# A change to a kernel

A Trainium2 kernel in raw Bass. Each change is traced through the code before it is run; then its result is given, and at the end why.

## The inputs

From the reference program:

~~~python
kernel_name = 'mk_cond_resid_d2_seqx_r4_108ae1'
~~~

The reference program's inputs, by name, type and shape:

~~~text
x: float32 [8, 256, 1024]
condB_coeff: float32 [8]
itok_B_6_15: int32 [8]
mask_Bx4096x4096_ik1: int32 [8, 1024, 1024]
L0_cond_W: float32 [1024, 1024]
L0_cond_b: float32 [1024]
L1_cond_base_weight: float32 [1024, 1024]
L1_cond_base_bias: float32 [1024]
L1_cond_lora_A_w: float32 [32, 16, 1024]
L1_cond_lora_B_w: float32 [32, 1024, 16]
~~~

## The kernel

This version passes the check below. Parts that the changes do not touch are left out, as marked.

~~~python
from contextlib import ExitStack
import concourse.bass as bass
from concourse import mybir
F32 = mybir.dt.float32
F32R = mybir.dt.float32r
I32 = mybir.dt.int32
ALU = mybir.AluOpType
ACT = mybir.ActivationFunctionType
P = 128
Q = 32
HALF = 512
def two_layer_kernel(nc, x, coeff, ids, mask, W0, b0, W1, b1, lora_a, lora_b, out):
    NB, S, D = x.shape
    NL, R, _ = lora_a.shape
    KT = D // P
    TG = HALF // P
    ST = S // P
    NS = NB * KT
    MS = 4
    WS = 3
    W0S = 3
    W1S = 3
    assert (NB, S, D, R) == (8, 256, 1024, 16) and NB * R == P
    Z0, L1B, HB, TB = 0, 4, 6, (5, 7)
# ... lines 25 to 34 left out
    WR = R + D + R
    EDGES = (0, 352, 696, D + R)
    ZB = ((0, 2, 3), (1, 6, 7))
    number = {u[:3]: n for n, u in enumerate(units)}
    def w1_place(c):
        return c if c < 3 else (c - 3) % 2
    def w1_last(c):
        return c - 3 if c < 5 else c - 2
    def copied(u):
        return sum(v[0] == "w0" for v in units[:u + 1])
    def parted(u):
        return sum(v[0] in ("w1", "a", "b") for v in units[:u + 1])
    def x_split(b, g):
        return 4 + 2 * (b - 1) + 2 - g
    def first_split(st, g):
        return 2 * st + g + 1
    def first_lo_split(st, g):
        return 2 * g + st + 1
    def l1_bank(n):
        if n < KT:
            return TB[0] if n == 0 else L1B
        return L1B + n % 2
    def z_cut(b, j):
        g = j if b % 2 == 0 else 2 - j
        lo, hi = EDGES[g], EDGES[g + 1]
        if b % 2 == 0:
            skip = R if j == 0 else 0
            return slice(lo, hi), slice(skip, hi - lo), slice(lo + skip - R, hi - R), slice(0, R)
        end = hi - R if j == 0 else hi
        return slice(R + lo, R + hi), slice(0, end - lo), slice(lo, end), slice(hi - lo - R, hi - lo)
    def sums_before(b):
        return 4 + 6 * (b - 1) if b else 0
    def moves_before(b):
        return 2 + 3 * (b - 1) if b else 0
    def stores_before(b):
        return 2 + 3 * (b - 1) if b else 0
    LAST = ((0, 0), (1, 0), (0, 1), (0, 2), (1, 1), (1, 2))
    HELD = ((1, 1), (1, 2))
    def sum_at(b, t):
        return LAST[t] if b == NB - 1 else divmod(t, 3)
    def h_hi_before(b):
        return 3 + 2 * (b - 1) if b else 0
    with ExitStack() as ctx:
        def sb(name, shape, dt=F32):
            return ctx.enter_context(nc.sbuf_tensor(name, shape, dt))
        def sem(name):
            return ctx.enter_context(nc.semaphore(name))
        w0t = sb("w0t", [P, KT, KT, P])
        w1hi = sb("w1hi", [P, KT, WR], F32R)
        w1lo = sb("w1lo", [P, KT, WR], F32R)
        whi = sb("whi", [P, WS, KT, P], F32R)
        wlo = sb("wlo", [P, WS, KT, P], F32R)
        wm = sb("wm", [P, MS, D])
        xraw_at = nc.sbuf_base
        xraw = sb("xraw", [P, S // Q, S])
        xrows = nc.alloc_sbuf_tensor_at("xrows", [P, ST, D], F32, offset=xraw_at)
        xt_at = nc.sbuf_base
        xt = sb("xt", [P, TG, S])
        zeros = nc.alloc_sbuf_tensor_at("zeros", [P, HALF], F32R, offset=xt_at)
        xhl_at = nc.sbuf_base
        xhl = sb("xhl", [P, 2, KT, 2 * S], F32R)
        w0raw = nc.alloc_sbuf_tensor_at("w0raw", [P, W0S, D], F32, offset=xhl_at + KT * 2 * S * 4)
        bsort = nc.alloc_sbuf_tensor_at("bsort", [P, KT, P], F32, offset=xhl_at + KT * 2 * S * 4 + W0S * D * 4)
        yhl = sb("yhl", [P, 2, 2 * S], F32R)
        ysum_at = nc.sbuf_base
        ysum = sb("ysum", [P, 2, S])
        b0row = nc.alloc_sbuf_tensor_at("b0row", [KT, P], F32, offset=ysum_at)
        zst_at = nc.sbuf_base
        zst = sb("zst", [P, ST, D])
        w1raw = [nc.alloc_sbuf_tensor_at(f"w1raw{s}", [P, KT, P], F32, offset=zst_at + s * 4096 if s < 2 else xt_at) for s in range(W1S)]
        braw_at = nc.sbuf_base
        braw = sb("braw", [P, D])
        h_rows = nc.alloc_sbuf_tensor_at("h_rows", [Q, ST, P], F32, offset=braw_at)
        bt_at = nc.sbuf_base
        bt = sb("bt", [P, D], F32R)
        araw = nc.alloc_sbuf_tensor_at("araw", [P, D], F32, offset=bt_at)
        ht = sb("ht", [P, S], F32R)
        at = sb("at", [P, KT, 2 * P], F32R)
        bhl_at = nc.sbuf_base
        bhl = sb("bhl", [P, 2, D], F32R)
        b1raw = nc.alloc_sbuf_tensor_at("b1raw", [1, D], F32, offset=bhl_at)
        b1lo = nc.alloc_sbuf_tensor_at("b1lo", [1, D], F32R, offset=bhl_at)
        b1hi = nc.alloc_sbuf_tensor_at("b1hi", [1, D], F32R, offset=bhl_at + D * 4)
        ident = sb("ident", [P, P])
        b0col = sb("b0col", [P, KT])
# ... lines 120 to 124 left out
        ps = ctx.enter_context(nc.psum_tensor("ps", [P, 8, HALF], F32))
# ... lines 126 to 156 left out
        x_hi = sem("x_hi")
        x_lo = sem("x_lo")
        first_made = sem("first_made")
        first_hi = sem("first_hi")
        first_lo = sem("first_lo")
        w_made = sem("w_made")
        w_hi = sem("w_hi")
        w_lo = sem("w_lo")
        l1_done = sem("l1_done")
        y_half = sem("y_half")
        y_made = sem("y_made")
        y_hi = sem("y_hi")
        y_lo = sem("y_lo")
        l2_done = sem("l2_done")
# ... lines 171 to 180 left out
        def part_views(u, part):
            kind, c, h, bank = units[u]
            src = ps[:, bank, :]
            if kind == "w1":
                return (w1hi, w1lo)[part][:, c, R + h * HALF:R + (h + 1) * HALF], src
            if kind == "a":
                dst = at[:, 4 * h:4 * h + 4, :].rearrange("p k (b two r) -> p k b two r", b=NB, two=2)
                return dst[:, :, :, part, :], src.rearrange("p (k b r) -> p k b r", k=4, b=NB)
            dst = bhl[:, part, :].rearrange("p (m o) -> p o m", o=KT)[:, 4 * h:4 * h + 4, :]
            return dst, src.rearrange("p (o m) -> p o m", o=4)
        @block.sync
        def _(sp):
            def load_mask(n):
                b, c = divmod(n, KT)
                s = n % MS
                if n >= MS:
                    sp.wait_ge(w_lo, n - MS + 1)
                src = mask[b].rearrange("(p k) o -> p k o", k=KT)[:, :, c * P:(c + 1) * P]
                dst = wm[:, s, :].bitcast(I32).rearrange("p (k o) -> p k o", k=KT)
                sp.dma_start(dst, src).then_inc(mask_in[s], 16)
            def load_x(b):
                if b == 1:
                    sp.wait_ge(unit_turned, number["x", 1, 1] + 1)
                else:
                    sp.wait_ge(x_turned, 2 * (b - 1))
                for r in range(S // Q):
                    src = x[b, r * Q:(r + 1) * Q, :].rearrange("q (a f) -> a q f", f=S)
                    sp.dma_start(xraw[:, r, :], src).then_inc(x_in, 16)
            def load_rows(st):
                sp.dma_start(xrows[:, st, :], x[0, st * P:(st + 1) * P, :]).then_inc(rows_in[st], 16)
            def load_b0():
                sp.dma_start(b0row[:, :], b0.rearrange("(c p) -> c p", p=P)).then_inc(b0_in, 16)
            def load_b1():
                sp.dma_start(b1raw[:, :], b1.rearrange("(e o) -> e o", e=1)).then_inc(b1_in, 16)
            def load_w0(c):
                s = c % W0S
                if c >= W0S:
                    sp.wait_ge(unit_turned, number["w0", c - W0S, 1] + 1)
                sp.dma_start(w0raw[:, s, :], W0[c * P:(c + 1) * P, :]).then_inc(w0_in[c], 16)
            def load_w1(c):
                if c == 2:
                    sp.wait_ge(unit_turned, number["w0", 1, 0] + 1)
                elif c > 2:
                    sp.wait_ge(unit_turned, number["w1", w1_last(c), 1] + 1)
                src = W1.rearrange("(m p) k -> p m k", p=P)[:, :, c * P:(c + 1) * P]
                sp.dma_start(w1raw[w1_place(c)][:, :, :], src).then_inc(w1_in[c], 16)
            def read_names(adapters):
                return [sp.value_load(id_row[0:1, e:e + 1], min_val=0, max_val=NL - 1) for e in adapters]
            def load_a(adapters):
                for e in adapters:
                    src = lora_a[bass.ds(names[e], 1)].rearrange("e r d -> (e r) d")
                    sp.dma_start(araw[e * R:(e + 1) * R, :], src).then_inc(a_in, 16)
            def load_b(adapters):
                for e in adapters:
                    src = lora_b[bass.ds(names[e], 1)].rearrange("e (p o) r -> (e p) (o r)", p=P)
                    sp.dma_start(braw[:, e * P:(e + 1) * P], src).then_inc(b_in, 16)
            def move_bias():
                sp.wait_ge(consts_set, 3)
                sp.wait_ge(bias_hi, 1)
                sp.dma_start(bt[80:81, :].bitcast(F32), b1hi[:, :].bitcast(F32)).then_inc(bias_moved, 16)
                sp.wait_ge(bias_lo, 1)
                sp.dma_start(bt[81:82, :].bitcast(F32), b1lo[:, :].bitcast(F32)).then_inc(bias_moved, 16)
            def load_bt(b):
                if b == 0:
                    sp.wait_ge(parts_lo, parted(number["b", 0, 1]))
                else:
                    sp.wait_ge(z_done, sums_before(b))
                rows = slice(b * R, (b + 1) * R)
                for r in range(0, 80, R):
                    sp.dma_start(bt[r:r + R, :].bitcast(F32), bhl[rows, 0, :].bitcast(F32)).then_inc(bt_in, 16)
                sp.dma_start(bt[96:96 + R, :].bitcast(F32), bhl[rows, 1, :].bitcast(F32)).then_inc(bt_in, 16)
            def store_z(b, q):
                st = q // 2 if b == 0 else q // 3
                if q % 2 == 0:
                    sp.wait_ge(z_moved_act, moves_before(b) + q // 2 + 1)
                else:
                    sp.wait_ge(z_moved_dve, moves_before(b) + q // 2 + 1)
                cols = slice(q % 2 * HALF, (q % 2 + 1) * HALF) if b == 0 else z_cut(b, q % 3)[2]
                sp.dma_start(out[b, st * P:(st + 1) * P, cols], zst[:, st, cols]).then_inc(z_stored[st], 16)
            def store_last(t):
                st, j = LAST[t]
                if t % 2 == 0 or t == 3:
                    sp.wait_ge(z_moved_act, moves_before(NB - 1) + (1 if t == 0 else 2))
                if t % 2 == 1:
                    sp.wait_ge(z_moved_dve, moves_before(NB - 1) + t // 2 + 1)
                cols = z_cut(NB - 1, j)[2]
                if t == 3:
                    other = z_cut(NB - 1, LAST[2][1])[2]
                    cols = slice(min(cols.start, other.start), max(cols.stop, other.stop))
                sp.dma_start(out[NB - 1, st * P:(st + 1) * P, cols], zst[:, st, cols]).then_inc(z_stored[st], 16)
# ... lines 271 to 326 left out
        def _(pool):
            def eye_w0(c):
                s = c % W0S
                pool.wait_ge(w0_in[c], 16)
                diag = w0raw[:, s, c * P:(c + 1) * P]
                nc.gpsimd.tensor_tensor(diag, diag, ident[:, :], ALU.add).then_inc(w0_eyed, 1)
            def eye_w1(c):
                pool.wait_ge(w1_in[c], 16)
                diag = w1raw[w1_place(c)][:, c, :]
                nc.gpsimd.tensor_tensor(diag, diag, ident[:, :], ALU.add).then_inc(w1_eyed, 1)
            def bias_parts():
                pool.wait_ge(b1_in, 16)
                nc.gpsimd.tensor_copy(b1hi[:, :], b1raw[:, :]).then_inc(bias_hi, 1)
                pool.wait_ge(bias_hi, 1)
                nc.gpsimd.tensor_tensor(b1lo[:, :], b1raw[:, :], b1hi[:, :].bitcast(F32), ALU.subtract).then_inc(bias_lo, 1)
            def clear_bt():
                pool.wait_ge(unit_turned, number["a", 0, 1] + 1)
                nc.gpsimd.memset(bt[:, :].bitcast(F32), 0.0).then_inc(consts_set, 1)
            def sort_b():
                pool.wait_ge(b_in, 16 * NB)
                nc.gpsimd.tensor_copy(bsort[:, :, :].rearrange("p o (b r) -> p o b r", b=NB),
                                      braw[:, :].rearrange("p (b o r) -> p o b r", b=NB, o=KT)).then_inc(b_sorted, 1)
            def place_a(b):
                if b == 1:
                    pool.wait_ge(parts_lo, parted(number["a", 0, 1]))
                elif b >= 3:
                    pool.wait_ge(l2_done, KT * (b - 1))
                slot = 0 if b % 2 == 0 else R + D
                for part, row in enumerate((w1hi, w1lo)):
                    nc.gpsimd.tensor_copy(row[:, :, slot:slot + R],
                                          at[:, :, (2 * b + part) * R:(2 * b + part + 1) * R].bitcast(F32)).then_inc(a_placed, 1)
            nc.gpsimd.memset(zeros[:, :].bitcast(F32), 0.0).then_inc(consts_set, 1)
            nc.gpsimd.memset(ht[:, :].bitcast(F32), 1.0).then_inc(consts_set, 1)
# ... lines 360 to 390 left out
        def _(act):
            def copy_w0(c, h):
                u = number["w0", c, h]
                act.wait_ge(unit_turned, u + 1)
                nc.scalar.activation(w0t[:, c, 4 * h:4 * h + 4, :],
                                     ps[:, units[u][3], :].rearrange("p (t o) -> p t o", t=TG),
                                     ACT.Copy).then_inc(w0_copied, 1)
            def split_hi(kind, c, h):
                u = number[kind, c, h]
                act.wait_ge(unit_turned, u + 1)
                if kind == "b":
                    act.wait_ge(bias_moved, 32)
                dst, src = part_views(u, 0)
                nc.scalar.activation(dst, src, ACT.Copy).then_inc(parts_hi, 1)
            def chunk_hi(n):
                act.wait_ge(w_made, n + 1)
                if n >= WS:
                    act.wait_ge(l1_done, n - WS + 1)
                b = n // KT
                nc.scalar.activation(whi[:, n % WS, :, :], wm[:, n % MS, :].rearrange("p (k o) -> p k o", k=KT),
                                     ACT.Identity, bias=cs_minus[:, b:b + 1]).then_inc(w_hi, 1)
            def half_chunk_hi(n, g):
                if g == 0:
                    act.wait_ge(first_made, n + 1)
                else:
                    act.wait_ge(w_made, n + 1)
                k = slice(g * TG, (g + 1) * TG)
                op = nc.scalar.activation(whi[:, n, k, :], wm[:, n, g * HALF:(g + 1) * HALF].rearrange("p (k o) -> p k o", k=TG),
                                          ACT.Identity, bias=cs_minus[:, 0:1])
                if g == 0:
                    op.then_inc(first_hi, 1)
                else:
                    op.then_inc(w_hi, 1)
            def rows_hi(b, g):
                act.wait_ge(x_turned, 2 * (b - 1) + 2 - g)
                if b == 1 and g == 1:
                    act.wait_ge(unit_turned, max(number["w0", 5, 1], number["b", 0, 1]) + 1)
                elif b == 1:
                    act.wait_ge(unit_turned, number["w0", KT - 1, 1] + 1)
                if b >= 2:
                    act.wait_ge(l1_done, KT * (b - 1))
                nc.scalar.activation(xhl[:, b % 2, g * TG:(g + 1) * TG, 0:S], xt[:, :, :], ACT.Copy).then_inc(x_hi, 1)
            def first_rows_hi(st, g):
                u = number["x", st, g]
                act.wait_ge(unit_turned, u + 1)
                nc.scalar.activation(xhl[:, 0, g * TG:(g + 1) * TG, st * P:(st + 1) * P],
                                     ps[:, units[u][3], :].rearrange("p (k m) -> p k m", k=TG),
                                     ACT.Copy).then_inc(x_hi, 1)
            def half_y(n):
                act.wait_ge(l1_done, n + 1)
                if n == 0:
                    act.wait_ge(b0_moved, 1)
                if n >= 2:
                    act.wait_ge(y_lo, n - 1)
                nc.scalar.activation(ysum[:, n % 2, :], ps[:, l1_bank(n), S:2 * S], ACT.Identity,
                                     bias=b0col[:, n % KT:n % KT + 1]).then_inc(y_half, 1)
            def y_parts_hi(n):
                act.wait_ge(y_made, n + 1)
                if n >= 2:
                    act.wait_ge(l2_done, n - 1)
                nc.scalar.activation(yhl[:, n % 2, 0:S], ysum[:, n % 2, :], ACT.Copy).then_inc(y_hi, 1)
            def first_h_parts_hi():
                act.wait_ge(h_done, 1)
                act.wait_ge(consts_set, 2)
                nc.scalar.activation(ht[0:2 * R, :], ps[0:2 * R, HB, 0:S], ACT.Copy).then_inc(h_hi, 1)
                nc.scalar.activation(ht[64:64 + R, :], ps[0:R, HB, S:2 * S], ACT.Copy).then_inc(h_hi, 1)
                act.wait_ge(h_hi, 1)
                nc.scalar.activation(ht[96:96 + R, :], ht[0:R, :].bitcast(F32), ACT.Copy).then_inc(h_hi, 1)
            def h_parts_hi(b):
                act.wait_ge(h_turned, b)
                act.wait_ge(h_cleared, 1)
                act.wait_ge(z_done, sums_before(b))
                nc.scalar.activation(ht[0:R, :], h_rows[0:R, :, :].rearrange("r t m -> r (t m)"), ACT.Copy).then_inc(h_hi, 1)
                act.wait_ge(h_hi, h_hi_before(b) + 1)
                nc.scalar.activation(ht[96:96 + R, :], ht[0:R, :].bitcast(F32), ACT.Copy).then_inc(h_hi, 1)
            def first_move_z(st):
                act.wait_ge(z_done, 2 * st + 1)
                nc.scalar.activation(zst[:, st, 0:HALF], ps[:, Z0 + 2 * st, :], ACT.Copy).then_inc(z_moved_act, 1)
            def move_z(b, t):
                st, j = sum_at(b, t)
                act.wait_ge(z_done, sums_before(b) + t + 1)
                act.wait_ge(z_stored[st], 16 * stores_before(b))
                _, cut, cols, _ = z_cut(b, j)
                nc.scalar.activation(zst[:, st, cols], ps[:, ZB[st][j], cut], ACT.Copy).then_inc(z_moved_act, 1)
# ... lines 475 to 480 left out
            first_rows_hi(0, 0)
            half_chunk_hi(0, 1)
            first_rows_hi(0, 1)
            first_rows_hi(1, 0)
            first_rows_hi(1, 1)
            copy_w0(1, 0)
            copy_w0(1, 1)
            half_chunk_hi(1, 0)
            half_chunk_hi(1, 1)
            half_y(0)
            y_parts_hi(0)
            split_hi("w1", 0, 0)
            split_hi("w1", 0, 1)
            for n in range(1, KT):
                if n + 1 < KT:
                    copy_w0(n + 1, 0)
                    copy_w0(n + 1, 1)
                if n == 3:
                    y_parts_hi(2)
                half_y(n)
                if n in (4, 5):
                    split_hi("b", 0, n - 4)
                chunk_hi(n + 1)
                if n != 2:
                    y_parts_hi(n)
                split_hi("w1", n, 0)
                split_hi("w1", n, 1)
                if n == 2:
                    split_hi("a", 0, 0)
                    split_hi("a", 0, 1)
                if n in (5, 6):
                    rows_hi(1, 6 - n)
            for n in range(KT, NS):
                b, c = divmod(n, KT)
                if n == KT:
                    chunk_hi(n + 1)
                if c == 0 and b >= 2:
                    h_parts_hi(b - 1)
                half_y(n)
                if n == KT:
                    first_h_parts_hi()
# ... lines 522 to 540 left out
        def _(dve):
            def split_lo(kind, c, h):
                u = number[kind, c, h]
                dve.wait_ge(parts_hi, parted(u))
                hi, src = part_views(u, 0)
                lo, _ = part_views(u, 1)
                nc.vector.tensor_tensor(lo, src, hi.bitcast(F32), ALU.subtract).then_inc(parts_lo, 1)
            def turn_rows(b, g):
                dve.wait_ge(x_in, 128 * b)
                dve.wait_ge(x_lo, x_split(b, g) - 1)
                if b == 1:
                    dve.wait_ge(unit_turned, number["w1", 2, 1] + 1)
                nc.vector.transpose(xt[:, :, :].rearrange("p t (n q) -> p n t q", q=Q),
                                    xraw[:, :, :].rearrange("p n (i k) -> p n k i", k=KT)[:, :, g * TG:(g + 1) * TG, :]).then_inc(x_turned, 1)
            def rows_lo(b, g):
                dve.wait_ge(x_hi, x_split(b, g))
                k = slice(g * TG, (g + 1) * TG)
                nc.vector.tensor_tensor(xhl[:, b % 2, k, S:2 * S], xt[:, :, :], xhl[:, b % 2, k, 0:S].bitcast(F32),
                                        ALU.subtract).then_inc(x_lo, 1)
            def first_rows_lo(st, g):
                u = number["x", st, g]
                dve.wait_ge(x_hi, first_split(st, g))
                k = slice(g * TG, (g + 1) * TG)
                nc.vector.tensor_tensor(xhl[:, 0, k, S + st * P:S + (st + 1) * P],
                                        ps[:, units[u][3], :].rearrange("p (k m) -> p k m", k=TG),
                                        xhl[:, 0, k, st * P:(st + 1) * P].bitcast(F32), ALU.subtract).then_inc(x_lo, 1)
            def make_w(n):
                b, c = divmod(n, KT)
                dve.wait_ge(mask_in[n % MS], 16 * (n // MS + 1))
                if b == 0:
                    dve.wait_ge(w0_copied, 2 * (c + 1))
                chunk = wm[:, n % MS, :]
                nc.vector.scalar_tensor_tensor(chunk, chunk.bitcast(I32), cs_twice[:, b:b + 1], w0t[:, c, :, :].rearrange("p k o -> p (k o)"),
                                               ALU.mult, ALU.add).then_inc(w_made, 1)
            def chunk_lo(n):
                dve.wait_ge(w_hi, n + 1)
                s = n % WS
                b = n // KT
                nc.vector.scalar_tensor_tensor(wlo[:, s, :, :], wm[:, n % MS, :].rearrange("p (k o) -> p k o", k=KT),
                                               cs_minus[:, b:b + 1], whi[:, s, :, :].bitcast(F32),
                                               ALU.add, ALU.subtract).then_inc(w_lo, 1)
            def half_make_w(n, g):
                dve.wait_ge(mask_in[n], 16)
                dve.wait_ge(w0_copied, 2 * n + g + 1)
                half = wm[:, n, g * HALF:(g + 1) * HALF]
                op = nc.vector.scalar_tensor_tensor(half, half.bitcast(I32), cs_twice[:, 0:1],
                                                    w0t[:, n, g * TG:(g + 1) * TG, :].rearrange("p k o -> p (k o)"), ALU.mult, ALU.add)
                if g == 0:
                    op.then_inc(first_made, 1)
                else:
                    op.then_inc(w_made, 1)
            def half_chunk_lo(n, g):
                if g == 0:
                    dve.wait_ge(first_hi, n + 1)
                else:
                    dve.wait_ge(w_hi, n + 1)
                k = slice(g * TG, (g + 1) * TG)
                op = nc.vector.scalar_tensor_tensor(wlo[:, n, k, :], wm[:, n, g * HALF:(g + 1) * HALF].rearrange("p (k o) -> p k o", k=TG),
                                                    cs_minus[:, 0:1], whi[:, n, k, :].bitcast(F32), ALU.add, ALU.subtract)
                if g == 0:
                    op.then_inc(first_lo, 1)
                else:
                    op.then_inc(w_lo, 1)
            def move_b0():
                dve.wait_ge(b0_turned, 1)
                nc.vector.tensor_copy(b0col[:, :], ps[:, L1B, 0:KT]).then_inc(b0_moved, 1)
            def make_y(n):
                dve.wait_ge(y_half, n + 1)
                row = ysum[:, n % 2, :]
                nc.vector.tensor_tensor(row, ps[:, l1_bank(n), 0:S], row, ALU.add).then_inc(y_made, 1)
            def y_parts_lo(n):
                dve.wait_ge(y_hi, n + 1)
                nc.vector.tensor_tensor(yhl[:, n % 2, S:2 * S], ysum[:, n % 2, :], yhl[:, n % 2, 0:S].bitcast(F32),
                                        ALU.subtract).then_inc(y_lo, 1)
            def first_h_parts_lo():
                dve.wait_ge(h_hi, 2)
                nc.vector.tensor_tensor(ht[32:32 + 2 * R, :], ps[0:2 * R, HB, 0:S], ht[0:2 * R, :].bitcast(F32),
                                        ALU.subtract).then_inc(h_lo, 1)
            def turn_h(b):
                dve.wait_ge(h_done, b + 1)
                if b >= 2:
                    dve.wait_ge(h_hi, h_hi_before(b))
                first = z_cut(b, 0)[3].start
                for a in range(P // Q):
                    op = nc.vector.transpose(h_rows[:, :, a * Q:(a + 1) * Q],
                                             ps[a * Q:(a + 1) * Q, ZB[0][0]:ZB[1][0] + 1, first:first + Q])
                op.then_inc(h_turned, 1)
            def h_parts_lo(b):
                dve.wait_ge(h_hi, h_hi_before(b) + 1)
                nc.vector.tensor_tensor(ht[32:32 + R, :], h_rows[0:R, :, :].rearrange("r t m -> r (t m)"), ht[0:R, :].bitcast(F32),
                                        ALU.subtract).then_inc(h_lo, 1)
            def first_move_z(st):
                dve.wait_ge(z_done, 2 * st + 2)
                nc.vector.tensor_copy(zst[:, st, HALF:], ps[:, Z0 + 2 * st + 1, :]).then_inc(z_moved_dve, 1)
            def move_z(b, t):
                st, j = sum_at(b, t)
                dve.wait_ge(z_done, sums_before(b) + t + 1)
                dve.wait_ge(z_stored[st], 16 * stores_before(b))
                _, cut, cols, _ = z_cut(b, j)
                nc.vector.tensor_copy(zst[:, st, cols], ps[:, ZB[st][j], cut]).then_inc(z_moved_dve, 1)
            dve.wait_ge(coeff_in, 16)
            dve.wait_ge(consts_set, 2)
            nc.vector.tensor_scalar(cs_rows[:, :], ht[0:NB, 0:P].bitcast(F32), cs_col[:, 0:1], None, ALU.mult).then_inc(coeff_spread, 1)
            dve.wait_ge(coeff_turned, 1)
            nc.vector.tensor_scalar(cs_twice[:, :], ps[:, L1B, 0:NB], 2.0, None, ALU.mult).then_inc(coeff_made, 1)
            nc.vector.tensor_scalar(cs_minus[:, :], ps[:, L1B, 0:NB], -1.0, None, ALU.mult).then_inc(coeff_made, 1)
            dve.wait_ge(coeff_made, 2)
            half_make_w(0, 0)
            half_make_w(0, 1)
            half_chunk_lo(0, 0)
            first_rows_lo(0, 0)
            half_chunk_lo(0, 1)
            first_rows_lo(1, 0)
            first_rows_lo(0, 1)
            first_rows_lo(1, 1)
            half_make_w(1, 0)
            half_make_w(1, 1)
            half_chunk_lo(1, 0)
            half_chunk_lo(1, 1)
            move_b0()
            make_y(0)
            y_parts_lo(0)
            split_lo("w1", 0, 0)
            split_lo("w1", 0, 1)
            for n in range(1, KT):
                make_w(n + 1)
                if n == 3:
                    y_parts_lo(2)
                if n == KT - 1:
                    rows_lo(1, 0)
                make_y(n)
                if n in (4, 5):
                    split_lo("b", 0, n - 4)
                chunk_lo(n + 1)
                if n != 2:
                    y_parts_lo(n)
                split_lo("w1", n, 0)
                if n == KT - 1:
                    make_w(KT + 1)
                split_lo("w1", n, 1)
                if n == 2:
                    split_lo("a", 0, 0)
                    split_lo("a", 0, 1)
                if n == 5:
                    rows_lo(1, 1)
                if n in (3, 6):
                    turn_rows(1, 2 - n // 3)
            for n in range(KT, NS):
                b, c = divmod(n, KT)
                if n == KT:
                    chunk_lo(n + 1)
# ... lines 692 to 714 left out
            for q in (1, 3, 5):
                move_z(NB - 1, q)
        @block.tensor
        def _(pe):
            def turn_unit(kind, c, h):
                u = number[kind, c, h]
                bank = units[u][3]
                before = [v for v in range(u) if units[v][3] == bank]
                if u == number["w0", 2, 0]:
                    pe.wait_ge(y_made, 1)
                if before and units[before[-1]][0] == "x":
                    pe.wait_ge(x_lo, first_lo_split(*units[before[-1]][1:3]))
                elif before and units[before[-1]][0] == "w0":
                    pe.wait_ge(w0_copied, copied(before[-1]))
                elif before:
                    pe.wait_ge(parts_lo, parted(before[-1]))
                if kind == "w0":
                    pe.wait_ge(w0_eyed, c + 1)
                    raw = w0raw[:, c % W0S, :].rearrange("p (j k) -> p k j", k=KT)
                    cut = [raw[:, 4 * h + m, :] for m in range(4)]
                elif kind == "w1":
                    pe.wait_ge(w1_eyed, c + 1)
                    cut = [w1raw[w1_place(c)][:, 4 * h + m, :] for m in range(4)]
                elif kind == "x":
                    pe.wait_ge(rows_in[c], 16)
                    raw = xrows[:, c, :].rearrange("p (j k) -> p k j", k=KT)
                    cut = [raw[:, 4 * h + m, :] for m in range(4)]
                elif kind == "a":
                    pe.wait_ge(a_in, 16 * NB)
                    cut = [araw[:, (4 * h + m) * P:(4 * h + m + 1) * P] for m in range(4)]
                else:
                    pe.wait_ge(b_sorted, 1)
                    cut = [bsort[:, 4 * h + m, :] for m in range(4)]
                for m in range(4):
                    op = nc.tensor.transpose(ps[:, bank, m * P:(m + 1) * P], cut[m], ident[:, :])
                op.then_inc(unit_turned, 1)
            def layer1(n, ks):
                b, c = divmod(n, KT)
                bank = l1_bank(n)
                s = n % WS
                if ks[0] == 0:
                    if n < 2:
                        pe.wait_ge(first_lo, n + 1)
                    else:
                        pe.wait_ge(w_lo, n + 1)
                    if n == 1:
                        pe.wait_ge(b0_moved, 1)
                    elif 0 < n <= KT:
                        pe.wait_ge(y_made, n)
                    elif n > KT:
                        pe.wait_ge(y_made, n - 1)
                    if n == KT + 1:
                        pe.wait_ge(parts_lo, parted(number["w1", KT - 1, 0]))
                    if c == 0 and b > 0:
                        pe.wait_ge(x_lo, x_split(b, 0))
                for k in ks:
                    if n < 2 and k == TG:
                        pe.wait_ge(w_lo, n + 1)
                    if n == 0 and k % TG == 0:
                        pe.wait_ge(x_lo, first_lo_split(ST - 1, k // TG))
                    nc.tensor.matmul(ps[:, bank, :], whi[:, s, k, :], xhl[:, b % 2, k, :],
                                     start=(k == 0), stop=False, skip_group_check=True)
                    op = nc.tensor.matmul(ps[:, bank, 0:S], wlo[:, s, k, :], xhl[:, b % 2, k, 0:S],
                                          start=False, stop=(k == KT - 1), skip_group_check=True)
                if ks[-1] == KT - 1:
                    op.then_inc(l1_done, 1)
            def first_layer1(ks, low):
                if ks[0] == 0 and not low:
                    pe.wait_ge(first_lo, 1)
                for k in ks:
                    if k == TG and not low:
                        pe.wait_ge(w_lo, 1)
                    if k % TG == 0 and low:
                        pe.wait_ge(x_lo, first_lo_split(ST - 1, k // TG))
                    elif k % TG == 0:
                        pe.wait_ge(x_hi, first_split(ST - 1, k // TG))
                    if low:
                        op = nc.tensor.matmul(ps[:, l1_bank(0), S:], whi[:, 0, k, :], xhl[:, 0, k, S:],
                                              start=(k == 0), stop=(k == KT - 1), skip_group_check=True)
                    else:
                        nc.tensor.matmul(ps[:, l1_bank(0), 0:S], whi[:, 0, k, :], xhl[:, 0, k, 0:S],
                                         start=(k == 0), stop=False, skip_group_check=True)
                        nc.tensor.matmul(ps[:, l1_bank(0), 0:S], wlo[:, 0, k, :], xhl[:, 0, k, 0:S],
                                         start=False, stop=(k == KT - 1), skip_group_check=True)
                if low and ks[-1] == KT - 1:
                    op.then_inc(l1_done, 1)
            def adapter_h(n):
                b, c = divmod(n, KT)
                if n == 0:
                    pe.wait_ge(parts_lo, parted(number["a", 0, 1]))
                pe.wait_ge(y_lo, n + 1)
                op = nc.tensor.matmul(ps[:, HB, :], at[:, c, b * 2 * R:b * 2 * R + P], yhl[:, n % 2, :],
                                      start=(c == 0), stop=(c == KT - 1))
                if n < 2:
                    op.then_inc(l2_done, 1)
                if c == KT - 1:
                    op.then_inc(h_done, 1)
            def first_layer2(c, st, oh):
                j = 2 * st + oh
                if j == 0:
                    pe.wait_ge(parts_lo, parted(number["w1", c, 1]))
                    pe.wait_ge(y_lo, c + 1)
                hi = yhl[:, c % 2, st * P:(st + 1) * P]
                lo = yhl[:, c % 2, S + st * P:S + (st + 1) * P]
                cols = slice(R + oh * HALF, R + (oh + 1) * HALF)
                nc.tensor.matmul(ps[:, Z0 + j, :], hi, w1hi[:, c, cols], start=(c == 0), stop=False)
                nc.tensor.matmul(ps[:, Z0 + j, :], hi, w1lo[:, c, cols], start=False, stop=False)
                op = nc.tensor.matmul(ps[:, Z0 + j, :], lo, w1hi[:, c, cols], start=False, stop=False)
                if j == 3 and c > 1:
                    op.then_inc(l2_done, 1)
            def layer2(n, st, j):
                b, c = divmod(n, KT)
                q = 3 * st + j
                if c == 0 and q == 0:
                    pe.wait_ge(a_placed, 2 * b)
                if c == 0 and b == 1 and q == 0:
                    pe.wait_ge(z_moved_act, 2)
                    pe.wait_ge(z_moved_dve, 2)
                elif c == 0 and b > 1 and q % 2 == 0:
                    pe.wait_ge(z_moved_act, moves_before(b - 1) + q // 2 + 1)
                elif c == 0 and b > 1:
# ... lines 836 to 843 left out
                if q == 5:
                    op.then_inc(l2_done, 1)
                if c == KT - 1 and q == 3:
                    op.then_inc(h_done, 1)
            def first_finish(st, oh):
                if st == 0 and oh == 0:
                    pe.wait_ge(h_hi, 3)
                    pe.wait_ge(h_lo, 1)
                    pe.wait_ge(bt_in, 96)
                    pe.wait_ge(bias_moved, 32)
                nc.tensor.matmul(ps[:, Z0 + 2 * st + oh, :], ht[:, st * P:(st + 1) * P],
                                 bt[:, oh * HALF:(oh + 1) * HALF], start=False, stop=True).then_inc(z_done, 1)
            def finish(b, st, j):
                if st == 0 and j == 0:
                    pe.wait_ge(h_hi, h_hi_before(b + 1))
                    pe.wait_ge(h_lo, b + 1)
                    pe.wait_ge(bt_in, 96 * (b + 1))
                _, cut, cols, _ = z_cut(b, j)
                nc.tensor.matmul(ps[:, ZB[st][j], cut], ht[:, st * P:(st + 1) * P], bt[:, cols],
                                 start=False, stop=True, skip_group_check=True).then_inc(z_done, 1)
            def turn_b0():
                pe.wait_ge(b0_in, 16)
                pe.wait_ge(coeff_made, 2)
                nc.tensor.transpose(ps[:, L1B, 0:KT], b0row[:, :], ident[0:KT, 0:KT]).then_inc(b0_turned, 1)
            def idle_products(count):
                for _ in range(count):
                    nc.tensor.matmul(ps[:, TB[0], :], zeros[:, 0:P], zeros[:, :], start=True, stop=True)
# ... lines 871 to 875 left out
            pe.wait_ge(coeff_spread, 1)
            nc.tensor.transpose(ps[:, L1B, 0:NB], cs_rows[:, :], ident[0:NB, 0:NB]).then_inc(coeff_turned, 1)
            idle_products(2)
            turn_unit("x", 0, 0)
            turn_unit("x", 0, 1)
            turn_unit("x", 1, 0)
            turn_unit("x", 1, 1)
            turn_b0()
            idle_products(3)
            turn_unit("w0", 1, 0)
            turn_unit("w0", 1, 1)
            first_layer1(range(0, 4), False)
            first_layer1(range(4, 8), False)
            first_layer1(range(0, 4), True)
            first_layer1(range(4, 8), True)
            for n in range(1, KT + 1):
                if n == 1:
                    layer1(n, range(0, 2))
                    turn_unit("w1", 0, 0)
                    turn_unit("w1", 0, 1)
                    layer1(n, range(2, 4))
                    turn_unit("w0", n + 1, 0)
                    layer1(n, range(4, 6))
                    turn_unit("w0", n + 1, 1)
                    layer1(n, range(6, 8))
                elif n + 1 < KT:
                    layer1(n, range(0, 2))
                    turn_unit("w0", n + 1, 0)
                    layer1(n, range(2, 4))
                    turn_unit("w0", n + 1, 1)
                    if n == 3:
                        adapter_h(0)
                        adapter_h(1)
                    layer1(n, range(4, 6))
                    layer1(n, range(6, 8))
                else:
                    for k in range(0, KT, 2):
                        layer1(n, range(k, k + 2))
                m = n - 1
                if n in (4, 5):
                    turn_unit("b", 0, n - 4)
                if m >= 2:
                    adapter_h(m)
                first_layer2(m, 0, 0)
                if n < KT:
                    turn_unit("w1", n, 0)
                first_layer2(m, 0, 1)
# ... lines 923 to 935 left out
            for n in range(KT + 1, NS):
                b, c = divmod(n, KT)
                m = n - 1
                if c == 0:
                    layer1(n, range(0, 4))
                    pe.wait_ge(y_lo, m + 1)
                    layer2(m, 0, 0)
                    layer2(m, 1, 0)
# ... lines 944 to 951 left out
                else:
                    layer1(n, range(0, 8))
                    pe.wait_ge(y_lo, m + 1)
                    for st in range(ST):
                        for j in range(3):
                            if n < NS - 1 or (st, j) not in HELD:
                                layer2(m, st, j)
            pe.wait_ge(y_lo, NS)
            layer2(NS - 1, 0, 0)
            layer2(NS - 1, 1, 0)
# ... lines 962 to 970 left out
_INS = ["x", "condB_coeff", "itok_B_6_15", "mask_Bx4096x4096_ik1", "L0_cond_W", "L0_cond_b",
        "L1_cond_base_weight", "L1_cond_base_bias", "L1_cond_lora_A_w", "L1_cond_lora_B_w"]
_OUTS = [((8, 256, 1024), "float32")]
def kernel(**inputs):
# ... lines 975 to 980 left out
    for name in _INS:
        a = _np.ascontiguousarray(inputs[name])
        arrays[f"in_{name}_dram"] = a
        args.append(nc.dram_tensor(f"in_{name}_dram", a.shape, _mybir.dt.from_np(a.dtype), kind="ExternalInput").ap())
    for i, (shape, dtype) in enumerate(_OUTS):
        dt = _mybir.dt.from_np(_np.dtype(dtype))
        args.append(nc.dram_tensor(f"out_{i}_dram", shape, dt, kind="ExternalOutput").ap())
# ... lines 988 to 992 left out
~~~

## The check

Each version is built for the chip and then run in the instruction-level simulator with its race detector on. The run must end, and the outputs must be finite and agree with the reference within bounds. A version can fail by a data race, a semaphore race, a deadlock, NaN or inf, wrong values, a read of memory that it has not written, or a refusal by the build. The simulator fills memory that was never written with NaN and refuses most reads of bytes that still belong to an earlier tile.

## Change 1, to the kernel above

~~~diff
--- before.py
+++ after.py
@@ -50,6 +50,8 @@
         return 2 * st + g + 1
     def first_lo_split(st, g):
         return 2 * g + st + 1
+    def y_slot(n):
+        return n % 3 if n < KT else n % 2
     def l1_bank(n):
         if n < KT:
             return TB[0] if n == 0 else L1B
@@ -95,9 +97,9 @@
         xhl = sb("xhl", [P, 2, KT, 2 * S], F32R)
         w0raw = nc.alloc_sbuf_tensor_at("w0raw", [P, W0S, D], F32, offset=xhl_at + KT * 2 * S * 4)
         bsort = nc.alloc_sbuf_tensor_at("bsort", [P, KT, P], F32, offset=xhl_at + KT * 2 * S * 4 + W0S * D * 4)
-        yhl = sb("yhl", [P, 2, 2 * S], F32R)
-        ysum_at = nc.sbuf_base
-        ysum = sb("ysum", [P, 2, S])
+        ysum_at = nc.sbuf_base + 2 * 2 * S * 4
+        yhl = sb("yhl", [P, 3, 2 * S], F32R)
+        ysum = nc.alloc_sbuf_tensor_at("ysum", [P, 2, S], F32, offset=ysum_at)
         b0row = nc.alloc_sbuf_tensor_at("b0row", [KT, P], F32, offset=ysum_at)
         zst_at = nc.sbuf_base
         zst = sb("zst", [P, ST, D])
@@ -436,18 +438,24 @@
                 nc.scalar.activation(xhl[:, 0, g * TG:(g + 1) * TG, st * P:(st + 1) * P],
                                      ps[:, units[u][3], :].rearrange("p (k m) -> p k m", k=TG),
                                      ACT.Copy).then_inc(x_hi, 1)
-            def half_y(n):
+            def first_y_hi(n):
                 act.wait_ge(l1_done, n + 1)
                 if n == 0:
                     act.wait_ge(b0_moved, 1)
-                if n >= 2:
-                    act.wait_ge(y_lo, n - 1)
+                if n >= 3:
+                    act.wait_ge(l2_done, n - 2)
+                nc.scalar.activation(yhl[:, n % 3, 0:S], ps[:, l1_bank(n), 0:S], ACT.Identity,
+                                     bias=b0col[:, n:n + 1]).then_inc(y_hi, 1)
+            def half_y(n):
+                act.wait_ge(l1_done, n + 1)
+                if n == KT:
+                    act.wait_ge(l2_done, KT - 2)
+                act.wait_ge(y_lo, n - 1)
                 nc.scalar.activation(ysum[:, n % 2, :], ps[:, l1_bank(n), S:2 * S], ACT.Identity,
                                      bias=b0col[:, n % KT:n % KT + 1]).then_inc(y_half, 1)
             def y_parts_hi(n):
-                act.wait_ge(y_made, n + 1)
-                if n >= 2:
-                    act.wait_ge(l2_done, n - 1)
+                act.wait_ge(y_made, n - KT + 1)
+                act.wait_ge(l2_done, n - 1)
                 nc.scalar.activation(yhl[:, n % 2, 0:S], ysum[:, n % 2, :], ACT.Copy).then_inc(y_hi, 1)
             def first_h_parts_hi():
                 act.wait_ge(h_done, 1)
@@ -487,8 +495,7 @@
             copy_w0(1, 1)
             half_chunk_hi(1, 0)
             half_chunk_hi(1, 1)
-            half_y(0)
-            y_parts_hi(0)
+            first_y_hi(0)
             split_hi("w1", 0, 0)
             split_hi("w1", 0, 1)
             for n in range(1, KT):
@@ -496,13 +503,12 @@
                     copy_w0(n + 1, 0)
                     copy_w0(n + 1, 1)
                 if n == 3:
-                    y_parts_hi(2)
-                half_y(n)
+                    first_y_hi(2)
                 if n in (4, 5):
                     split_hi("b", 0, n - 4)
                 chunk_hi(n + 1)
                 if n != 2:
-                    y_parts_hi(n)
+                    first_y_hi(n)
                 split_hi("w1", n, 0)
                 split_hi("w1", n, 1)
                 if n == 2:
@@ -604,8 +610,12 @@
             def move_b0():
                 dve.wait_ge(b0_turned, 1)
                 nc.vector.tensor_copy(b0col[:, :], ps[:, L1B, 0:KT]).then_inc(b0_moved, 1)
+            def first_y_lo(n):
+                dve.wait_ge(y_hi, n + 1)
+                nc.vector.scalar_tensor_tensor(yhl[:, n % 3, S:2 * S], ps[:, l1_bank(n), 0:S], b0col[:, n:n + 1],
+                                               yhl[:, n % 3, 0:S].bitcast(F32), ALU.add, ALU.subtract).then_inc(y_lo, 1)
             def make_y(n):
-                dve.wait_ge(y_half, n + 1)
+                dve.wait_ge(y_half, n - KT + 1)
                 row = ysum[:, n % 2, :]
                 nc.vector.tensor_tensor(row, ps[:, l1_bank(n), 0:S], row, ALU.add).then_inc(y_made, 1)
             def y_parts_lo(n):
@@ -658,22 +668,20 @@
             half_chunk_lo(1, 0)
             half_chunk_lo(1, 1)
             move_b0()
-            make_y(0)
-            y_parts_lo(0)
+            first_y_lo(0)
             split_lo("w1", 0, 0)
             split_lo("w1", 0, 1)
             for n in range(1, KT):
                 make_w(n + 1)
                 if n == 3:
-                    y_parts_lo(2)
+                    first_y_lo(2)
                 if n == KT - 1:
                     rows_lo(1, 0)
-                make_y(n)
                 if n in (4, 5):
                     split_lo("b", 0, n - 4)
                 chunk_lo(n + 1)
                 if n != 2:
-                    y_parts_lo(n)
+                    first_y_lo(n)
                 split_lo("w1", n, 0)
                 if n == KT - 1:
                     make_w(KT + 1)
@@ -721,7 +729,7 @@
                 bank = units[u][3]
                 before = [v for v in range(u) if units[v][3] == bank]
                 if u == number["w0", 2, 0]:
-                    pe.wait_ge(y_made, 1)
+                    pe.wait_ge(y_lo, 1)
                 if before and units[before[-1]][0] == "x":
                     pe.wait_ge(x_lo, first_lo_split(*units[before[-1]][1:3]))
                 elif before and units[before[-1]][0] == "w0":
@@ -748,62 +756,62 @@
                 for m in range(4):
                     op = nc.tensor.transpose(ps[:, bank, m * P:(m + 1) * P], cut[m], ident[:, :])
                 op.then_inc(unit_turned, 1)
-            def layer1(n, ks):
-                b, c = divmod(n, KT)
-                bank = l1_bank(n)
+            def first_layer1(n, ks, low=None):
                 s = n % WS
-                if ks[0] == 0:
+                if ks[0] == 0 and not low:
                     if n < 2:
                         pe.wait_ge(first_lo, n + 1)
                     else:
                         pe.wait_ge(w_lo, n + 1)
                     if n == 1:
                         pe.wait_ge(b0_moved, 1)
-                    elif 0 < n <= KT:
-                        pe.wait_ge(y_made, n)
-                    elif n > KT:
-                        pe.wait_ge(y_made, n - 1)
-                    if n == KT + 1:
+                    elif n > 1:
+                        pe.wait_ge(y_lo, n)
+                for k in ks:
+                    if n < 2 and k == TG and not low:
+                        pe.wait_ge(w_lo, n + 1)
+                    if n == 0 and k % TG == 0 and low:
+                        pe.wait_ge(x_lo, first_lo_split(ST - 1, k // TG))
+                    elif n == 0 and k % TG == 0:
+                        pe.wait_ge(x_hi, first_split(ST - 1, k // TG))
+                    if not low:
+                        nc.tensor.matmul(ps[:, l1_bank(n), 0:S], whi[:, s, k, :], xhl[:, 0, k, 0:S],
+                                         start=(k == 0), stop=False, skip_group_check=True)
+                    if low is not False:
+                        op = nc.tensor.matmul(ps[:, l1_bank(n), 0:S], whi[:, s, k, :], xhl[:, 0, k, S:],
+                                              start=False, stop=(low is True and k == KT - 1), skip_group_check=True)
+                    if not low:
+                        op = nc.tensor.matmul(ps[:, l1_bank(n), 0:S], wlo[:, s, k, :], xhl[:, 0, k, 0:S],
+                                              start=False, stop=(low is None and k == KT - 1), skip_group_check=True)
+                if ks[-1] == KT - 1 and low is not False:
+                    op.then_inc(l1_done, 1)
+            def layer1(n, ks):
+                b, c = divmod(n, KT)
+                bank = l1_bank(n)
+                s = n % WS
+                if ks[0] == 0:
+                    pe.wait_ge(w_lo, n + 1)
+                    if n == KT:
+                        pe.wait_ge(y_lo, KT)
+                    elif n == KT + 1:
                         pe.wait_ge(parts_lo, parted(number["w1", KT - 1, 0]))
-                    if c == 0 and b > 0:
+                    else:
+                        pe.wait_ge(y_made, n - 1 - KT)
+                    if c == 0:
                         pe.wait_ge(x_lo, x_split(b, 0))
                 for k in ks:
-                    if n < 2 and k == TG:
-                        pe.wait_ge(w_lo, n + 1)
-                    if n == 0 and k % TG == 0:
-                        pe.wait_ge(x_lo, first_lo_split(ST - 1, k // TG))
                     nc.tensor.matmul(ps[:, bank, :], whi[:, s, k, :], xhl[:, b % 2, k, :],
                                      start=(k == 0), stop=False, skip_group_check=True)
                     op = nc.tensor.matmul(ps[:, bank, 0:S], wlo[:, s, k, :], xhl[:, b % 2, k, 0:S],
                                           start=False, stop=(k == KT - 1), skip_group_check=True)
                 if ks[-1] == KT - 1:
                     op.then_inc(l1_done, 1)
-            def first_layer1(ks, low):
-                if ks[0] == 0 and not low:
-                    pe.wait_ge(first_lo, 1)
-                for k in ks:
-                    if k == TG and not low:
-                        pe.wait_ge(w_lo, 1)
-                    if k % TG == 0 and low:
-                        pe.wait_ge(x_lo, first_lo_split(ST - 1, k // TG))
-                    elif k % TG == 0:
-                        pe.wait_ge(x_hi, first_split(ST - 1, k // TG))
-                    if low:
-                        op = nc.tensor.matmul(ps[:, l1_bank(0), S:], whi[:, 0, k, :], xhl[:, 0, k, S:],
-                                              start=(k == 0), stop=(k == KT - 1), skip_group_check=True)
-                    else:
-                        nc.tensor.matmul(ps[:, l1_bank(0), 0:S], whi[:, 0, k, :], xhl[:, 0, k, 0:S],
-                                         start=(k == 0), stop=False, skip_group_check=True)
-                        nc.tensor.matmul(ps[:, l1_bank(0), 0:S], wlo[:, 0, k, :], xhl[:, 0, k, 0:S],
-                                         start=False, stop=(k == KT - 1), skip_group_check=True)
-                if low and ks[-1] == KT - 1:
-                    op.then_inc(l1_done, 1)
             def adapter_h(n):
                 b, c = divmod(n, KT)
                 if n == 0:
                     pe.wait_ge(parts_lo, parted(number["a", 0, 1]))
                 pe.wait_ge(y_lo, n + 1)
-                op = nc.tensor.matmul(ps[:, HB, :], at[:, c, b * 2 * R:b * 2 * R + P], yhl[:, n % 2, :],
+                op = nc.tensor.matmul(ps[:, HB, :], at[:, c, b * 2 * R:b * 2 * R + P], yhl[:, y_slot(n), :],
                                       start=(c == 0), stop=(c == KT - 1))
                 if n < 2:
                     op.then_inc(l2_done, 1)
@@ -814,8 +822,8 @@
                 if j == 0:
                     pe.wait_ge(parts_lo, parted(number["w1", c, 1]))
                     pe.wait_ge(y_lo, c + 1)
-                hi = yhl[:, c % 2, st * P:(st + 1) * P]
-                lo = yhl[:, c % 2, S + st * P:S + (st + 1) * P]
+                hi = yhl[:, y_slot(c), st * P:(st + 1) * P]
+                lo = yhl[:, y_slot(c), S + st * P:S + (st + 1) * P]
                 cols = slice(R + oh * HALF, R + (oh + 1) * HALF)
                 nc.tensor.matmul(ps[:, Z0 + j, :], hi, w1hi[:, c, cols], start=(c == 0), stop=False)
                 nc.tensor.matmul(ps[:, Z0 + j, :], hi, w1lo[:, c, cols], start=False, stop=False)
@@ -884,33 +892,36 @@
             idle_products(3)
             turn_unit("w0", 1, 0)
             turn_unit("w0", 1, 1)
-            first_layer1(range(0, 4), False)
-            first_layer1(range(4, 8), False)
-            first_layer1(range(0, 4), True)
-            first_layer1(range(4, 8), True)
+            first_layer1(0, range(0, 4), False)
+            first_layer1(0, range(4, 8), False)
+            first_layer1(0, range(0, 4), True)
+            first_layer1(0, range(4, 8), True)
             for n in range(1, KT + 1):
                 if n == 1:
-                    layer1(n, range(0, 2))
+                    first_layer1(n, range(0, 2))
                     turn_unit("w1", 0, 0)
                     turn_unit("w1", 0, 1)
-                    layer1(n, range(2, 4))
+                    first_layer1(n, range(2, 4))
                     turn_unit("w0", n + 1, 0)
-                    layer1(n, range(4, 6))
+                    first_layer1(n, range(4, 6))
                     turn_unit("w0", n + 1, 1)
-                    layer1(n, range(6, 8))
+                    first_layer1(n, range(6, 8))
                 elif n + 1 < KT:
-                    layer1(n, range(0, 2))
+                    first_layer1(n, range(0, 2))
                     turn_unit("w0", n + 1, 0)
-                    layer1(n, range(2, 4))
+                    first_layer1(n, range(2, 4))
                     turn_unit("w0", n + 1, 1)
                     if n == 3:
                         adapter_h(0)
                         adapter_h(1)
-                    layer1(n, range(4, 6))
-                    layer1(n, range(6, 8))
+                    first_layer1(n, range(4, 6))
+                    first_layer1(n, range(6, 8))
                 else:
                     for k in range(0, KT, 2):
-                        layer1(n, range(k, k + 2))
+                        if n < KT:
+                            first_layer1(n, range(k, k + 2))
+                        else:
+                            layer1(n, range(k, k + 2))
                 m = n - 1
                 if n in (4, 5):
                     turn_unit("b", 0, n - 4)
~~~

### Trace

1. The hunks, in order.
- New `y_slot(n)`: `n % 3` below KT=8, else `n % 2`.
- `yhl` grows to 3 slots. `ysum` and `b0row` sit at `nc.sbuf_base + 2 * 2 * S * 4`, inside it.
- ACT: new `first_y_hi`; `half_y` and `y_parts_hi` get changed waits (`l2_done`, `y_lo`, `y_made`).
- ACT order: `half_y(0)`, `y_parts_hi(0)` and the loop's `half_y(n)` are replaced by `first_y_hi`.
- DVE: new `first_y_lo`; `make_y` waits `n - KT + 1`; the loop loses `make_y(n)`.
- PE: `turn_unit` for w0 2,0 waits `y_lo` 1 in place of `y_made` 1.
- PE: `first_layer1(n, ks, low)` serves n<8 in columns 0:S of one bank; `layer1` serves n>=8.
- PE: `adapter_h` and `first_layer2` read `y_slot`, and the calls are renamed.

2. Space and aliasing. One slot is 2*256*4 = 2048 bytes. Three slots take 6144 bytes, as the old `yhl` (4096) plus `ysum` (2048) did. `ysum` lies at +4096, exactly slot 2, and later addresses are unchanged. `b0row` covers the first 512 bytes of slot 2 on 8 partitions. Its reader `turn_b0` precedes `b0_moved`, and ACT waits `b0_moved` in `first_y_hi(0)` before it ever writes slot 2. That order holds.

3. Does `half_y(8)` overwrite slot 2 while chunk 5 is still being read? `l2_done` rises once per chunk: `adapter_h(0)` and `adapter_h(1)` give 2, then `first_layer2(c,1,1)` for c>1. It reaches 6 after chunk 5. `if n == KT: act.wait_ge(l2_done, KT - 2)` asks for 6, so the write is ordered. `half_y(9)` follows on ACT under that wait. `y_parts_hi(8)` takes slot 0, last used by chunk 6, and waits `l2_done` 7. `y_parts_hi(9)` takes slot 1, last used by chunk 7, and waits 8. All close.

4. Counts at the switch to the second form. `y_half` and `y_made` first rise at n=8. `make_y(8)` waits 1, `y_parts_hi(8)` waits `y_made` 1, and `layer1(10)` waits `y_made` 10-1-8 = 1, which is the release of bank 4. `y_hi` is 9 after `y_parts_hi(8)`, and `y_parts_lo(8)` waits 9. `layer1(8)` reuses bank 4 after chunk 7 and waits `y_lo` 8; `first_y_lo(7)` itself waited for `first_y_hi(7)`, so both readers are covered.

5. Accumulation. For n=0 in bank 5, the first pass starts at k=0 with `start=True` and ends with stop False. The low pass uses `start=False` in the same columns, with stop at k=7 and one `l1_done` increment. For n>=1, `low=None`: the first product starts, `whi` times x-low follows, and `wlo` times x-high stops at k=7. The Trainium skill's PSUM page says that `first_mm` clears the bank's bits and that later matmuls add where the bit is set, so the sums are right. x-low for n>=1 was already waited for at n=0.

6. Operands of `first_y_lo`: one tensor from PSUM, one from SBUF, and a [P,1] fp32 scalar. The PSUM page allows one PSUM tensor input per VectorE instruction, so this is legal. `b0col` is written earlier on DVE, and `b0_moved` reaches ACT and then returns through `y_hi`, which orders it.

7. Bank 5 after n=0: w0 2,0 waits `y_lo` 1. That needs `first_y_lo(0)`, behind `l1_done` 1, and PE has already issued the matmuls giving it. No cycle there.

8. The loop, first trips. For n=1, `first_layer1(1)` waits `first_lo` 2 and `b0_moved`, and it turns w0 2 in the middle. ACT runs `copy_w0(2,*)`, `chunk_hi(2)`, `first_y_hi(1)`; DVE runs `make_w(2)`, `chunk_lo(2)`, `first_y_lo(1)`, so `y_lo` reaches 2. For n=2, `first_layer1(2)` waits `w_lo` 3 and `y_lo` 2, both met. PE then turns w0 3 and finishes chunk 2, so `l1_done` is 3.

9. Who releases bank 4 for n=3? `first_layer1(3, range(0, 2))` reaches `elif n > 1: pe.wait_ge(y_lo, n)`, hence `y_lo` 3, which comes only from `first_y_lo(2)`. On DVE, trip n=2 skips it (`if n != 2: first_y_lo(n)`). It runs at n=3, after `make_w(n + 1)`, that is `make_w(4)`.

10. What does `make_w(4)` need? With b=0 and c=4 it waits `w0_copied` 2*(4+1) = 10. Two copies per chunk means that chunks 0 to 3 give 8, and 10 needs `copy_w0(4,1)`. ACT runs that at trip n=3, and it waits `unit_turned` for unit w0 4,1.

11. Where does PE turn w0 4? In the `elif n + 1 < KT` branch at n=3: `first_layer1(n, range(0, 2))` comes first, then `turn_unit("w0", n + 1, 0)`, with the second half later still. PE is stopped in the former on `y_lo` 3. The Trainium skill's overview gives each engine its own instruction stream and program counter, and its PSUM page has MATMULs start in program order, so the transposes behind that wait cannot start.

12. Can another path break the cycle? ACT's `first_y_hi(2)` also stands after `copy_w0(4,0)` and `copy_w0(4,1)` in trip 3, so ACT is stuck before it too. `y_lo` has no other printed increment early enough: `y_parts_lo` waits `y_hi` 9. In the old order, `half_y(2)` and `make_y(2)` ran in trip 2, and PE waited `y_made` 3, so only the hi/lo parts were delayed to trip 3. The removed calls carried that release. The left-out lines 923 to 935 come after chunk m's first products and have no place to move the printed turn of w0 4 ahead of the wait.

13. Weighing. Slots, counts, operands and accumulation close. The cycle is PE `y_lo` 3, then DVE `make_w(4)`, then ACT `copy_w0(4,*)`, then PE's turn of w0 4. It holds on every schedule, and no earlier fault was found. The forecast is a deadlock in chunk 3.

Verdict before the run: it deadlocks (chance of passing: 3 in 100).

### Result

The version deadlocked.

~~~text
DeadlockException: Deadlock detected!
simulate(): machine quiescent with 38 timeline(s) still parked — deadlock:
  core 0 I-1499: parked on SemWait { wait: SyncWait { sync_type: semaphore, id: 144, ant_name: Some("w0_copied"), wait_mode: sem_ge_imm, wait_value: Some(10), wait_reg: None }, receive_overhead_ns: 7 }
  core 0 I-219: parked on SemWait { wait: SyncWait { sync_type: semaphore, id: 143, ant_name: Some("unit_turned"), wait_mode: sem_ge_imm, wait_value: Some(22), wait_reg: None }, receive_overhead_ns: 0 }
  core 0 I-2443: parked on SemWait { wait: SyncWait { sync_type: semaphore, id: 162, ant_name: Some("y_lo"), wait_mode: sem_ge_imm, wait_value: Some(3), wait_reg: None }, receive_overhead_ns: 29 }
[cut]
~~~

## Trying a fix

Steps 9 to 12 found it: `y_lo` 3 is `first_layer1(3)`, and `w0_copied` 10 is `make_w(4)`. `unit_turned` 22 is likely `load_w0(7)`, a bystander; the message is cut. Both engines must make chunk 2's parts in trip 2, since slot 2 needs no `l2_done` wait.

~~~diff
--- before.py
+++ after.py
@@ -503,11 +503,8 @@
                     copy_w0(n + 1, 0)
                     copy_w0(n + 1, 1)
-                if n == 3:
-                    first_y_hi(2)
                 if n in (4, 5):
                     split_hi("b", 0, n - 4)
                 chunk_hi(n + 1)
-                if n != 2:
-                    first_y_hi(n)
+                first_y_hi(n)
                 split_hi("w1", n, 0)
                 split_hi("w1", n, 1)
@@ -674,6 +671,4 @@
             for n in range(1, KT):
                 make_w(n + 1)
-                if n == 3:
-                    first_y_lo(2)
                 if n == KT - 1:
                     rows_lo(1, 0)
@@ -681,6 +676,5 @@
                     split_lo("b", 0, n - 4)
                 chunk_lo(n + 1)
-                if n != 2:
-                    first_y_lo(n)
+                first_y_lo(n)
                 split_lo("w1", n, 0)
                 if n == KT - 1:
~~~

In trip 2 `first_y_hi(2)` needs only `l1_done` 3, so `y_lo` reaches 3 before `make_w(4)`. The order of increments of `y_hi` and `y_lo` stays chunk by chunk, and no bytes move. `first_y_hi(3)` waits `l2_done` 1 from `adapter_h(0)`, whose adapter parts are split at the end of trip 2. The remaining risk is a second fault behind the deadlock, in the switch at chunk 8 or in left-out lines; passing is much the likelier outcome. Chance of passing: 88 in 100.

The patched version passed the check.

The pass confirms that the cycle was the only fault the check found; it does not confirm the reading of `unit_turned` 22, which rests on the left-out unit list, and the patched version was not run on a chip. The patch cures the fault, gives up nothing of the change and adds no wait. "must make chunk 2's parts in trip 2" is too strong: ahead of `copy_w0(4, 0)` and `make_w(4)` in trip 3 breaks the printed cycle too.

## Why change 1 failed

The deciding rule, from the code, is that each engine meets its waits in program order, so a release may not stand behind a wait that only work queued after the released engine's own wait can meet. Before the change, `half_y(2)` and `make_y(2)` kept that rule from trip 2. A chip would hang too: the Trainium skill's page on hangs lists unsatisfiable semaphore waits as a cause (not run).

The trace in hindsight. The forecast was right, and steps 9 to 12 decided it. Step 12 partly rested on left-out lines, in "have no place to move the printed turn of w0 4 ahead of the wait"; the message bears out the conclusion. The patched version keeps the slot aliasing of steps 2 and 3, the counts of step 4, the accumulation of step 5 and the operand form of step 6, so its pass settles those doubts for the check.

To carry over. When a change moves or merges a release into a later call, recheck which call now satisfies the next writer's wait. Follow every wait queued ahead of that call back, and see whether it needs work that the waiting engine has queued behind its own wait.
